# Software pipelining of the layernorm statistics in the preamble loop over batches

A Trainium2 kernel in raw Bass, reviewed for correctness before it was run.

## The reference

~~~python
import numpy as np
import jax
import jax.numpy as jnp
def _softmax(x, axis=-1):
    return jax.nn.softmax(x, axis=axis)
def _gelu(x):
    return jax.nn.gelu(x, approximate=True)
def _silu(x):
    return jax.nn.silu(x)
def _sigmoid(x):
    return jax.nn.sigmoid(x)
def _layernorm(x, axis=-1, eps=1e-05):
    m = jnp.mean(x, axis=axis, keepdims=True)
    v = jnp.var(x, axis=axis, keepdims=True)
    return (x - m) / jnp.sqrt(v + eps)
def _scatter_add(tgt, idx, src, axis=0):
    return tgt.at[idx].add(src)
def _segment_sum(src, seg, n):
    return jax.ops.segment_sum(src, seg, n)
kernel_name = 'mk_recurrent_d1_jaxref_r8_69c168'
def setup_inputs(seed: int=0):
    np.random.seed(seed)
    _w = jnp.asarray
    def _L0_attn_setup():
        import jax, jax.numpy as jnp
        import numpy as np
        DIM = 128
        HEADS = 16
        HEAD_DIM = DIM // HEADS
        B, S = (4, 512)
        key = jax.random.key(seed)
        ks = jax.random.split(key, 8)
        sc = 1.0 / np.sqrt(DIM)
        return {'x': jax.random.normal(ks[0], (B, S, DIM), dtype=jnp.float32), 'Wq': jax.random.normal(ks[1], (DIM, DIM), dtype=jnp.float32) * sc, 'Wk': jax.random.normal(ks[2], (DIM, DIM), dtype=jnp.float32) * sc, 'Wv': jax.random.normal(ks[3], (DIM, DIM), dtype=jnp.float32) * sc, 'Wp': jax.random.normal(ks[4], (DIM, DIM), dtype=jnp.float32) * sc, 'bp': jnp.zeros((DIM,), dtype=jnp.float32), 'conv_w': jax.random.normal(ks[5], (DIM, 3), dtype=jnp.float32) * (1.0 / np.sqrt(3.0)), 'conv_b': jnp.zeros((DIM,), dtype=jnp.float32)}
    _L0_attn_in = _L0_attn_setup()
    def _L0_ffn_setup():
        import jax, jax.numpy as jnp
        import numpy as np
        DIM = 128
        DEPTH = 6
        HEADS = 16
        DIM_HEAD = 64
        WINDOW = 32
        INNER = HEADS * DIM_HEAD
        DIM_INNER = int(DIM * 4 * 2 / 3)
        QK_SCALE = 8.0
        def shift_tokens(t):
            a, s = jnp.split(t, 2, -1)
            s = jnp.pad(s, ((0, 0), (1, 0), (0, 0)))[:, :-1]
            return jnp.concatenate([a, s], -1)
        def l2norm(t):
            return t / jnp.maximum(jnp.linalg.norm(t, axis=-1, keepdims=True), 1e-12)
        def rotate_half(x):
            x1, x2 = jnp.split(x, 2, -1)
            return jnp.concatenate([-x2, x1], -1)
        def rotary_tables(n):
            half = jnp.arange(0, DIM_HEAD, 2, dtype=jnp.float32)
            inv_freq = 1.0 / 10000.0 ** (half / DIM_HEAD)
            t = jnp.arange(n, dtype=jnp.float32)
            freqs = t[:, None] * inv_freq[None, :]
            freqs = jnp.concatenate([freqs, freqs], -1)
            base_scale = (half + 0.4 * DIM_HEAD) / (1.4 * DIM_HEAD)
            power = (t - n // 2) / (WINDOW // 2)
            scale = base_scale[None, :] ** power[:, None]
            scale = jnp.concatenate([scale, scale], -1)
            return (freqs, scale)
        def local_attention(q, k, v):
            b, h, n, d = q.shape
            w = WINDOW
            nw = n // w
            bq = q.reshape(b, h, nw, w, d)
            bk = k.reshape(b, h, nw, w, d)
            bv = v.reshape(b, h, nw, w, d)
            def look(t):
                p = jnp.pad(t, ((0, 0), (0, 0), (1, 0), (0, 0), (0, 0)))
                return jnp.concatenate([p[:, :, :nw], p[:, :, 1:]], axis=3)
            bk2, bv2 = (look(bk), look(bv))
            seq = jnp.arange(n).reshape(nw, w)
            seq_p = jnp.pad(seq, ((1, 0), (0, 0)), constant_values=-1)
            jt = jnp.concatenate([seq_p[:nw], seq_p[1:]], axis=1)
            it = seq[:, :, None]
            jb = jt[:, None, :]
            mask = (it < jb) | (it > jb + w) | (jb == -1)
            sim = jnp.einsum('bhwie,bhwje->bhwij', bq, bk2) * QK_SCALE
            sim = jnp.where(mask, -jnp.finfo(sim.dtype).max, sim)
            attn = jax.nn.softmax(sim, -1)
            out = jnp.einsum('bhwij,bhwje->bhwie', attn, bv2)
            return out.reshape(b, h, n, d)
        def attn_layer(x, Wqkv, qs, ksc, Wo):
            b, n, _ = x.shape
            qkv = x @ Wqkv
            q, k, v = jnp.split(qkv, 3, -1)
            sh = lambda t: t.reshape(b, n, HEADS, DIM_HEAD).transpose(0, 2, 1, 3)
            q, k, v = (sh(q), sh(k), sh(v))
            q = l2norm(q) * qs
            k = l2norm(k) * ksc
            freqs, scale = rotary_tables(n)
            cos, sin = (jnp.cos(freqs), jnp.sin(freqs))
            q = q * cos * scale + rotate_half(q) * sin * scale
            inv = 1.0 / scale
            k = k * cos * inv + rotate_half(k) * sin * inv
            out = local_attention(q, k, v)
            out = out.transpose(0, 2, 1, 3).reshape(b, n, INNER)
            return out @ Wo
        def ffn_layer(x, g, bln, W1, b1, W2, b2):
            mu = x.mean(-1, keepdims=True)
            var = ((x - mu) ** 2).mean(-1, keepdims=True)
            xn = (x - mu) / jnp.sqrt(var + 1e-05) * g + bln
            hg = xn @ W1 + b1
            a, gate = jnp.split(hg, 2, -1)
            return a * jax.nn.gelu(gate, approximate=False) @ W2 + b2
        key = jax.random.key(seed)
        ks = jax.random.split(key, 8)
        B, N = (2, 256)
        init = lambda k, shape: jax.random.normal(k, shape, jnp.float32) * 0.02
        return {'x': jax.random.normal(ks[0], (B, N, DIM), jnp.float32), 'Wqkv': init(ks[1], (DEPTH, DIM, 3 * INNER)), 'q_scale': jnp.ones((DEPTH, DIM_HEAD), jnp.float32), 'k_scale': jnp.ones((DEPTH, DIM_HEAD), jnp.float32), 'Wo': init(ks[2], (DEPTH, INNER, DIM)), 'ln_g': jnp.ones((DEPTH, DIM), jnp.float32), 'ln_b': jnp.zeros((DEPTH, DIM), jnp.float32), 'W1': init(ks[3], (DEPTH, DIM, 2 * DIM_INNER)), 'b1': jnp.zeros((DEPTH, 2 * DIM_INNER), jnp.float32), 'W2': init(ks[4], (DEPTH, DIM_INNER, DIM)), 'b2': jnp.zeros((DEPTH, DIM), jnp.float32)}
    _L0_ffn_in = _L0_ffn_setup()
    _d = {'L0_attn_x': _L0_attn_in['x'], 'L0_attn_Wq': _L0_attn_in['Wq'], 'L0_attn_Wk': _L0_attn_in['Wk'], 'L0_attn_Wv': _L0_attn_in['Wv'], 'L0_attn_Wp': _L0_attn_in['Wp'], 'L0_attn_bp': _L0_attn_in['bp'], 'L0_attn_conv_w': _L0_attn_in['conv_w'], 'L0_attn_conv_b': _L0_attn_in['conv_b'], 'L0_ffn_Wqkv': _L0_ffn_in['Wqkv'], 'L0_ffn_q_scale': _L0_ffn_in['q_scale'], 'L0_ffn_k_scale': _L0_ffn_in['k_scale'], 'L0_ffn_Wo': _L0_ffn_in['Wo'], 'L0_ffn_ln_g': _L0_ffn_in['ln_g'], 'L0_ffn_ln_b': _L0_ffn_in['ln_b'], 'L0_ffn_W1': _L0_ffn_in['W1'], 'L0_ffn_b1': _L0_ffn_in['b1'], 'L0_ffn_W2': _L0_ffn_in['W2'], 'L0_ffn_b2': _L0_ffn_in['b2']}
    _x0 = _d['L0_attn_x']
    _d['L0_attn_x'] = jax.random.normal(jax.random.fold_in(jax.random.key(seed), 1), (8, 256, 128), dtype=_x0.dtype)
    del _x0
    return _d
def reference(L0_attn_x, L0_attn_Wq, L0_attn_Wk, L0_attn_Wv, L0_attn_Wp, L0_attn_bp, L0_attn_conv_w, L0_attn_conv_b, L0_ffn_Wqkv, L0_ffn_q_scale, L0_ffn_k_scale, L0_ffn_Wo, L0_ffn_ln_g, L0_ffn_ln_b, L0_ffn_W1, L0_ffn_b1, L0_ffn_W2, L0_ffn_b2):
    def _L0_attn_ref(x, Wq, Wk, Wv, Wp, bp, conv_w, conv_b):
        import jax, jax.numpy as jnp
        import numpy as np
        DIM = 128
        HEADS = 16
        HEAD_DIM = DIM // HEADS
        B, S = (4, 512)
        b, s, d = x.shape
        def split_heads(t):
            return t.reshape(b, s, HEADS, HEAD_DIM).transpose(0, 2, 1, 3)
        q = split_heads(x @ Wq.T)
        k = split_heads(x @ Wk.T)
        v = split_heads(x @ Wv.T)
        q = jax.nn.elu(q) + 1.0
        k = jax.nn.elu(k) + 1.0
        kv_state = jnp.einsum('bhnd,bhne->bhde', k, v)
        k_state = k.sum(axis=2)
        attn_out = jnp.einsum('bhnd,bhde->bhne', q, kv_state)
        denom = jnp.maximum(jnp.einsum('bhnd,bhd->bhn', q, k_state), 1e-06)[..., None]
        attn_out = (attn_out / denom).transpose(0, 2, 1, 3).reshape(b, s, d)
        xp = jnp.pad(x, ((0, 0), (1, 1), (0, 0)))
        local = xp[:, :-2, :] * conv_w[:, 0] + xp[:, 1:-1, :] * conv_w[:, 1] + xp[:, 2:, :] * conv_w[:, 2] + conv_b
        return (attn_out + local) @ Wp.T + bp
    def _L0_ffn_ref(x, Wqkv, q_scale, k_scale, Wo, ln_g, ln_b, W1, b1, W2, b2):
        import jax, jax.numpy as jnp
        import numpy as np
        DIM = 128
        DEPTH = 6
        HEADS = 16
        DIM_HEAD = 64
        WINDOW = 32
        INNER = HEADS * DIM_HEAD
        DIM_INNER = int(DIM * 4 * 2 / 3)
        QK_SCALE = 8.0
        def shift_tokens(t):
            a, s = jnp.split(t, 2, -1)
            s = jnp.pad(s, ((0, 0), (1, 0), (0, 0)))[:, :-1]
            return jnp.concatenate([a, s], -1)
        def l2norm(t):
            return t / jnp.maximum(jnp.linalg.norm(t, axis=-1, keepdims=True), 1e-12)
        def rotate_half(x):
            x1, x2 = jnp.split(x, 2, -1)
            return jnp.concatenate([-x2, x1], -1)
        def rotary_tables(n):
            half = jnp.arange(0, DIM_HEAD, 2, dtype=jnp.float32)
            inv_freq = 1.0 / 10000.0 ** (half / DIM_HEAD)
            t = jnp.arange(n, dtype=jnp.float32)
            freqs = t[:, None] * inv_freq[None, :]
            freqs = jnp.concatenate([freqs, freqs], -1)
            base_scale = (half + 0.4 * DIM_HEAD) / (1.4 * DIM_HEAD)
            power = (t - n // 2) / (WINDOW // 2)
            scale = base_scale[None, :] ** power[:, None]
            scale = jnp.concatenate([scale, scale], -1)
            return (freqs, scale)
        def local_attention(q, k, v):
            b, h, n, d = q.shape
            w = WINDOW
            nw = n // w
            bq = q.reshape(b, h, nw, w, d)
            bk = k.reshape(b, h, nw, w, d)
            bv = v.reshape(b, h, nw, w, d)
            def look(t):
                p = jnp.pad(t, ((0, 0), (0, 0), (1, 0), (0, 0), (0, 0)))
                return jnp.concatenate([p[:, :, :nw], p[:, :, 1:]], axis=3)
            bk2, bv2 = (look(bk), look(bv))
            seq = jnp.arange(n).reshape(nw, w)
            seq_p = jnp.pad(seq, ((1, 0), (0, 0)), constant_values=-1)
            jt = jnp.concatenate([seq_p[:nw], seq_p[1:]], axis=1)
            it = seq[:, :, None]
            jb = jt[:, None, :]
            mask = (it < jb) | (it > jb + w) | (jb == -1)
            sim = jnp.einsum('bhwie,bhwje->bhwij', bq, bk2) * QK_SCALE
            sim = jnp.where(mask, -jnp.finfo(sim.dtype).max, sim)
            attn = jax.nn.softmax(sim, -1)
            out = jnp.einsum('bhwij,bhwje->bhwie', attn, bv2)
            return out.reshape(b, h, n, d)
        def attn_layer(x, Wqkv, qs, ksc, Wo):
            b, n, _ = x.shape
            qkv = x @ Wqkv
            q, k, v = jnp.split(qkv, 3, -1)
            sh = lambda t: t.reshape(b, n, HEADS, DIM_HEAD).transpose(0, 2, 1, 3)
            q, k, v = (sh(q), sh(k), sh(v))
            q = l2norm(q) * qs
            k = l2norm(k) * ksc
            freqs, scale = rotary_tables(n)
            cos, sin = (jnp.cos(freqs), jnp.sin(freqs))
            q = q * cos * scale + rotate_half(q) * sin * scale
            inv = 1.0 / scale
            k = k * cos * inv + rotate_half(k) * sin * inv
            out = local_attention(q, k, v)
            out = out.transpose(0, 2, 1, 3).reshape(b, n, INNER)
            return out @ Wo
        def ffn_layer(x, g, bln, W1, b1, W2, b2):
            mu = x.mean(-1, keepdims=True)
            var = ((x - mu) ** 2).mean(-1, keepdims=True)
            xn = (x - mu) / jnp.sqrt(var + 1e-05) * g + bln
            hg = xn @ W1 + b1
            a, gate = jnp.split(hg, 2, -1)
            return a * jax.nn.gelu(gate, approximate=False) @ W2 + b2
        for i in range(DEPTH):
            x = attn_layer(shift_tokens(x), Wqkv[i], q_scale[i], k_scale[i], Wo[i]) + x
            x = ffn_layer(shift_tokens(x), ln_g[i], ln_b[i], W1[i], b1[i], W2[i], b2[i]) + x
        return x
    x = L0_attn_x
    xn = _layernorm(x, axis=-1)
    s = _L0_attn_ref(xn, L0_attn_Wq, L0_attn_Wk, L0_attn_Wv, L0_attn_Wp, L0_attn_bp, L0_attn_conv_w, L0_attn_conv_b)
    g = _silu(_L0_ffn_ref(xn, L0_ffn_Wqkv, L0_ffn_q_scale, L0_ffn_k_scale, L0_ffn_Wo, L0_ffn_ln_g, L0_ffn_ln_b, L0_ffn_W1, L0_ffn_b1, L0_ffn_W2, L0_ffn_b2))
    x = x + s * g
    return x
_drawn_inputs = setup_inputs
def setup_inputs(seed=0):
    import zlib
    import numpy as np
    out = dict(_drawn_inputs(seed))
    spreads = {'L0_attn_bp': (0.0, 0.1),
     'L0_attn_conv_b': (0.0, 0.1),
     'L0_ffn_q_scale': (1.0, 0.6),
     'L0_ffn_k_scale': (1.0, 0.6),
     'L0_ffn_ln_g': (1.0, 0.6),
     'L0_ffn_ln_b': (0.0, 0.8),
     'L0_ffn_b1': (0.0, 0.8),
     'L0_ffn_b2': (0.0, 0.1)}
    factors = {'L0_attn_Wq': 6.454, 'L0_attn_Wk': 3.438, 'L0_ffn_W1': 3.175, 'L0_ffn_W2': 3.13}
    for name, (base, spread) in spreads.items():
        noise = np.random.default_rng([zlib.crc32(name.encode()), seed]).standard_normal(out[name].shape)
        drawn = base * np.exp(spread * noise) if base else spread * noise
        out[name] = jnp.asarray(drawn.astype(out[name].dtype))
    for name, factor in factors.items():
        out[name] = (out[name] * factor).astype(out[name].dtype)
    return out
~~~

## The kernel before

This version passed the check below.

Parts that the change does not touch are left out, as marked.

~~~python
from contextlib import ExitStack
import numpy as np
import concourse.bass as bass
from concourse import mybir
F32 = mybir.dt.float32
F32R = mybir.dt.float32r
BF16 = mybir.dt.bfloat16
ALU = mybir.AluOpType
ACT = mybir.ActivationFunctionType
AX = mybir.AxisListType.X
P = 128
BATCHES, TOKENS, DIM = 8, 256, 128
DEPTH, HEADS, HEAD, WINDOW = 6, 16, 64, 32
INNER = HEADS * HEAD
FF = DIM * 4 * 2 // 3
QK_SCALE = 8.0
ALL = BATCHES * TOKENS
TILES = TOKENS // P
OCTET = 8 * HEAD
PAIRS = OCTET // P
CHUNKS = INNER // P
UNITS = 4
STEPS = DEPTH * BATCHES
LAG = 3
SLICES = 8
SLICE = 3 * INNER // SLICES
FF_ROWS = [min(P, FF - P * i) for i in range((FF + P - 1) // P)]
FF_N = len(FF_ROWS)
MASKED = -1.0e30
SQ_SCALE = 2.0 ** 16
LN_EPS = 1e-5
LINEAR_HEAD = DIM // HEADS
PRE_DVE = ["center", "var", "newton_a", "newton_b", "rstd", "xn", "keep", "q_neg", "k_neg", "v_copy",
           "conv_mid", "conv_left", "conv_right", "q_feat", "k_feat", "kv_state", "k_state", "den",
           "den_inv", "attn", "mix"]
PRE_ACT = ["square", "ln", "rsqrt", "q_exp", "k_exp", "out"]
PRE_PE = ["mean", "var", "qkv", "state", "read", "out"]
def build(nc, x, wq, wk, wv, wp, bp, conv_w, conv_b, wqkv, q_scale, k_scale, wo, ln_g, ln_b, w1, b1, w2, b2,
          rotary, masks, eye, head_block, out):
    with ExitStack() as ctx:
        def sb(name, shape, dt=F32):
            return ctx.enter_context(nc.sbuf_tensor(name, shape, dt))
        def bank(name):
            return ctx.enter_context(nc.psum_tensor(name, [P, 512], F32))
        def sem(name):
            return ctx.enter_context(nc.semaphore(name))
        x_in = sb("x_in", [P, ALL])
        x_run = sb("x_run", [P, ALL])
        s_out = sb("s_out", [P, ALL])
        w_hi = sb("w_hi", [P, 2 * 3 * INNER], F32R)
        w_lo = sb("w_lo", [P, 2 * 3 * INNER], F32R)
        w_raw = sb("w_raw", [P, 2 * SLICE])
        wo_sb = sb("wo_sb", [P, CHUNKS, DIM])
        w1_sb = sb("w1_sb", [P, 2 * FF])
        w2_sb = sb("w2_sb", [P, FF_N, DIM])
        b1_sb = sb("b1_sb", [P, 2 * FF_N])
        b2_sb = sb("b2_sb", [P, 1])
        ln_sb = sb("ln_sb", [P, 2])
        table = sb("table", [P, DEPTH * 4 * TILES * HEAD])
        ident = sb("ident", [P, P])
        ident_b = sb("ident_b", [P, P], BF16)
        mask_b = sb("mask_b", [P, TILES, 512], BF16)
        mean_w = sb("mean_w", [P, P])
        xs_hi = sb("xs_hi", [P, TOKENS], F32R)
        xs_lo = sb("xs_lo", [P, TOKENS], F32R)
# ... lines 66 to 83 left out
        v_back = sb("v_back", [P, UNITS, OCTET])
        attn_t = sb("attn_t", [P, CHUNKS, TOKENS])
        x_mid = sb("x_mid", [P, 2 * TOKENS])
        xs = sb("xs", [P, TOKENS])
        xc = sb("xc", [P, TOKENS])
        lnt = sb("lnt", [P, 6, TOKENS])
        xn = sb("xn", [P, TOKENS])
        ff_a = sb("ff_a", [P, FF_N, TOKENS])
        ff_g = sb("ff_g", [P, FF_N, TOKENS])
        pre = qk_rot[:].rearrange("p a b c -> p (a b c)")
        wqt, wkvt, wpt = attn_t[:, 0, 0:P], attn_t[:, 1, :], attn_t[:, 2, 0:P]
        bp_sb, conv_sb, convb_sb = attn_t[:, 3, 0:1], attn_t[:, 3, 1:4], attn_t[:, 3, 4:5]
        block_sb = attn_t[:, 4, 0:P]
        ones = attn_t[:, 5, 0:P]
        qsc = attn_t[:, 6:8, :].rearrange("p a b -> p (a b)")
        ksc = prob[:, 0, 0:DEPTH * HEAD]
        rot_sb = squares[:, 0, 0:4 * TILES * HEAD]
        mask_f = qk[:, 0].rearrange("p a b -> p (a b)")
        ps_q, ps_k, ps_v, ps_qs, ps_tk, ps_po, ps_a, ps_f = (
            bank(n) for n in ("ps_q", "ps_k", "ps_v", "ps_qs", "ps_tk", "ps_po", "ps_a", "ps_f"))
        x_loaded, consts_loaded, raw_loaded, out_stored = sem("x_loaded"), sem("consts_loaded"), sem("raw_loaded"), sem("out_stored")
        wo_loaded, w1_loaded, w2_loaded, ln_loaded = (sem("wo_loaded_0"), sem("wo_loaded_1")), sem("w1_loaded"), sem("w2_loaded"), sem("ln_loaded")
        v_shifted = [sem(f"v_shifted_{j}") for j in range(UNITS)]
        memset_done, zeros_ready = sem("memset_done"), sem("zeros_ready")
        consts_ready, table_ready, w_split, w_rounded = sem("consts_ready"), sem("table_ready"), sem("w_split"), sem("w_rounded")
        pre_pe, pre_act, pre_dve = sem("pre_pe"), sem("pre_act"), sem("pre_dve")
        pool_passed = sem("pool_passed")
        x_ready, xs_rounded, xs_ready = sem("x_ready"), sem("xs_rounded"), sem("xs_ready")
        q_done, k_done, v_done = sem("q_done"), sem("k_done"), sem("v_done")
        tq_done, tk_done, pt_done, s_done, o_done = sem("tq_done"), sem("tk_done"), sem("pt_done"), sem("s_done"), sem("o_done")
        wo_half_done, wo_done, mean_done, var_done, ff1_done, ff2_done = sem("wo_half_done"), sem("wo_done"), sem("mean_done"), sem("var_done"), sem("ff1_done"), sem("ff2_done")
        q_squared, k_squared, v_copied, q_turned, k_turned, p_turned, exp_done, attn_copied = (
            sem(n) for n in ("q_squared", "k_squared", "v_copied", "q_turned", "k_turned", "p_turned", "exp_done", "attn_copied"))
        ssq_logged, rn_started, ln_squared, ln_logged, ln_started, ff1_copied, gelu_done, silu_exp = (
            sem(n) for n in ("ssq_logged", "rn_started", "ln_squared", "ln_logged", "ln_started", "ff1_copied", "gelu_done", "silu_exp"))
        q_scaled, k_scaled, ssq_done, ssq_clamped, rn_step, rnorm_done = (
            sem(n) for n in ("q_scaled", "k_scaled", "ssq_done", "ssq_clamped", "rn_step", "rnorm_done"))
        max_done, sub_done, sum_done, inv_done = sem("max_done"), sem("sub_done"), sem("sum_done"), sem("inv_done")
        xs_shifted, mid_done, centered, var_ready, ln_step, xn_ready, ff_mixed, final, final_step = (
            sem(n) for n in ("xs_shifted", "mid_done", "centered", "var_ready", "ln_step", "xn_ready", "ff_mixed", "final", "final_step"))
        q_added, k_added, q_normed, k_normed, p_normed = (
            sem(n) for n in ("q_added", "k_added", "q_normed", "k_normed", "p_normed"))
        CONSTS = 16 * 16
        def live(u):
            return not isinstance(u, int) or 0 <= u < UNITS * STEPS
        def live_batch(m):
            return not isinstance(m, int) or 0 <= m < STEPS
        def wait(eng, s, value):
            if not isinstance(value, int) or value > 0:
                eng.wait_ge(s, value)
        def columns(m):
            if isinstance(m, int):
                return slice(m % BATCHES * TOKENS, m % BATCHES * TOKENS + TOKENS)
# ... lines 137 to 139 left out
        def iterations(eng, body, last_layer_differs=False):
            for n in range(LAG):
                body(n)
            if last_layer_differs:
                with eng.Fori(LAG, (DEPTH - 1) * BATCHES) as n:
                    body(n)
                with eng.Fori((DEPTH - 1) * BATCHES, STEPS - 1) as n:
                    body(n, True)
                body(STEPS - 1)
            else:
# ... lines 150 to 163 left out
        def _(sp):
            for b in range(BATCHES):
                sp.dma_start(x_in[:, columns(b)], x[:, columns(b)]).then_inc(x_loaded, 16)
            for dst, src in ((rot_sb, rotary), (qsc[:, 0:DEPTH * HEAD], q_scale.partition_broadcast(P)),
                             (ksc, k_scale.partition_broadcast(P)), (wqt, wq), (wkvt[:, 0:P], wk),
                             (wkvt[:, P:2 * P], wv), (wpt, wp), (bp_sb, bp), (conv_sb, conv_w), (convb_sb, conv_b),
                             (block_sb, head_block), (ident[:], eye), (mask_f, masks)):
                sp.dma_start(dst, src).then_inc(consts_loaded, 16)
# ... lines 172 to 212 left out
            for k in range(2, SLICES):
                load_slice(k)
            def body(n, b=3, l=0, slices=True):
                if slices:
                    load_slice(n + SLICES)
# ... lines 218 to 243 left out
            for b in range(BATCHES):
                wait(sp, final, b + 1)
                sp.dma_start(out[:, columns(b)], s_out[:, columns(b)]).then_inc(out_stored, 16)
            sp.wait_ge(out_stored, 16 * BATCHES)
        @block.gpsimd
        def _(pool):
# ... lines 250 to 271 left out
            def split_slice(k):
# ... lines 273 to 278 left out
                passed()
                nc.gpsimd.tensor_tensor(w_lo[:, to], raw, w_hi[:, to].bitcast(F32), ALU.subtract).then_inc(w_split, 1)
            for k in range(SLICES):
                split_slice(k)
# ... lines 283 to 302 left out
                pool.wait_ge(gelu_done, m + 1)
                nc.gpsimd.tensor_tensor(ff_a[:], ff_a[:], ff_g[:], ALU.mult).then_inc(ff_mixed, 1)
            def body(n, last_layer=False):
                split = n < (DEPTH - 1) * BATCHES if isinstance(n, int) else not last_layer
                for j in range(UNITS):
                    u = UNITS * n + j
                    if live(u - 2):
                        divide(u - 2, j % 2)
                    if live(u):
                        add_halves(u, j % 2)
                    if j == 1 and live_batch(n - 3):
                        ff_gate(n - 3)
                    if j == 2 and split:
                        wait(pool, v_done, UNITS * n)
                        split_slice(n + SLICES)
                    if live(u):
                        normalise(u, j % 2)
            iterations(pool, body, last_layer_differs=True)
        @block.tensor
        def _(pe):
            def mm(o, lhs, rhs, start, stop, **kw):
                return nc.tensor.matmul(o, lhs, rhs, start=start, stop=stop, **kw)
            pe.wait_ge(x_loaded, 16 * BATCHES)
            pe.wait_ge(consts_ready, 1)
            pe.wait_ge(memset_done, 1)
            with pe.Fori(0, BATCHES) as b:
                def dve(step):
                    pe.wait_ge(pre_dve, b * len(PRE_DVE) + PRE_DVE.index(step) + 1)
                def act(step, ago=0):
                    pe.wait_ge(pre_act, b * len(PRE_ACT) + PRE_ACT.index(step) + 1)
                xn_b = pre[:, 0:TOKENS]
                mm(ps_q[:, 0:TOKENS], mean_w[:], x_in[:, columns(b)], True, True).then_inc(pre_pe, 1)
                act("square")
                mm(ps_k[:, 0:TOKENS], mean_w[:], pre[:, 512:768], True, True).then_inc(pre_pe, 1)
                dve("xn")
                mm(ps_qs[:, 0:TOKENS], wqt, xn_b, True, True)
                for t in range(TILES):
                    last = mm(ps_tk[:, 256 * t:256 * t + 256], pre[:, P * t:P * t + P], wkvt, True, True)
                last.then_inc(pre_pe, 1)
                dve("k_feat")
                kf = pre[:, 1024:1280]
                vf = pre[:, 1280:1536]
                for t in range(TILES):
                    mm(ps_v[:, 0:P], kf[:, P * t:P * t + P], vf[:, P * t:P * t + P], t == 0, t == TILES - 1)
                for t in range(TILES):
                    last = mm(ps_v[:, P:2 * P], kf[:, P * t:P * t + P], ones, t == 0, t == TILES - 1)
                last.then_inc(pre_pe, 1)
                dve("k_state")
                qf = pre[:, 768:1024]
                mm(ps_a[:, 0:TOKENS], lnt[:, 0, 0:P], qf, True, True)
                mm(ps_a[:, TOKENS:2 * TOKENS], lnt[:, 1, 0:P], qf, True, True).then_inc(pre_pe, 1)
                dve("mix")
                mm(ps_f[:, 0:TOKENS], wpt, lnt[:, 5, :], True, True).then_inc(pre_pe, 1)
                act("out")
            def turn_qk(u, i, s):
                ps, normed, read, done = ((ps_qs, q_normed, sub_done, tq_done), (ps_tk, k_normed, k_turned, tk_done))[i]
                wait(pe, read, u)
                pe.wait_ge(normed, u + 1)
                for c in range(PAIRS):
                    last = nc.tensor.transpose(ps[:, P * c:P * c + P], qk[:, s, i, P * c:P * c + P], ident[:])
                last.then_inc(done, 1)
            def turn_p(u, s):
                wait(pe, attn_copied, u)
                pe.wait_ge(p_normed, u + 1)
                for c in range(PAIRS):
                    last = nc.tensor.transpose(ps_po[:, P * c:P * c + P], prob[:, s, P * c:P * c + P], ident[:])
                last.then_inc(pt_done, 1)
            def project(n, j, i, ps, free, done):
                u = UNITS * n + j
                octet, tile = j // 2, j % 2
                if j == 0 and i == 0:
                    pe.wait_ge(xs_ready, n + 1)
                    pe.wait_ge(w_split, n // BATCHES * SLICES + SLICES)
                wait(pe, free, u)
                toks = slice(P * tile, P * tile + P)
                cols = span(n // BATCHES % 2 * (3 * INNER) + i * INNER + octet * OCTET, OCTET)
                mm(ps[:], xs_hi[:, toks], w_hi[:, cols], True, False)
                mm(ps[:], xs_hi[:, toks], w_lo[:, cols], False, False)
                mm(ps[:], xs_lo[:, toks], w_hi[:, cols], False, True).then_inc(done, 1)
            def scores(u, j, s):
                octet, tile = j // 2, j % 2
                pe.wait_ge(q_turned, u + 1)
                pe.wait_ge(k_turned, u + 1)
                mm(ps_qs[:], ident_b[:], mask_b[:, tile, :], True, True)
                for odd in range(2):
                    for c in range(PAIRS):
                        for half in range(2):
                            w = 2 * half + odd
                            g = 2 * c + half
                            last = mm(ps_qs[64 * odd:64 * odd + 64, 64 * g:64 * g + 64],
                                      q_bd[:, s, 4 * c + w].rearrange("p a b -> p (a b)"),
                                      k_t[:, octet, c, WINDOW * (4 * tile + w):WINDOW * (4 * tile + w) + 64],
                                      False, True, skip_group_check=True)
                last.then_inc(s_done, 1)
            def values(u, n, j, s):
                pe.wait_ge(p_turned, u + 1)
                pe.wait_ge(v_shifted[j], (n + 1) * (32 if j % 2 else 16))
                for head in range(2):
                    for c in range(PAIRS):
                        for odd in range(2):
                            v = v_own if odd else v_back
                            o = ps_po[64 * head:64 * head + 64, P * c:P * c + P].rearrange(
                                "p (h o q) -> p h o q", h=2, o=2)[:, :, odd, :]
                            last = mm(o, v[:, j, 64 * (2 * c + head):64 * (2 * c + head) + 64],
                                      p_bd[:, s, 4 * c + 2 * odd + head].rearrange("p a b -> p (a b)"), True, True,
                                      skip_group_check=True)
                last.then_inc(o_done, 1)
            def out_projection(m, h):
# ... lines 411 to 414 left out
                for c in range(CHUNKS // 2):
                    c += h * CHUNKS // 2
                    last = mm(ps_a[:, 0:TOKENS], wo_sb[:, c, :], attn_t[:, c, :], c == 0, c == CHUNKS - 1)
                last.then_inc((wo_half_done, wo_done)[h], 1)
            def ln_mean(m):
                pe.wait_ge(xs_shifted, 2 * m + 2)
                mm(ps_a[:, TOKENS:2 * TOKENS], mean_w[:], xs[:], True, True).then_inc(mean_done, 1)
            def ln_variance(m):
                pe.wait_ge(ln_squared, m + 1)
                wait(pe, ff1_copied, FF_N * m)
                mm(ps_f[:, 0:TOKENS], mean_w[:], lnt[:, 0, :], True, True).then_inc(var_done, 1)
            def ff_up(m, i):
                rows = FF_ROWS[i]
# ... lines 428 to 431 left out
                else:
                    pe.wait_ge(ff1_copied, FF_N * m + i)
                mm(ps_f[0:rows, 0:TOKENS], w1_sb[:, P * i:P * i + rows], xn[:], True, True)
                mm(ps_f[0:rows, TOKENS:2 * TOKENS], w1_sb[:, FF + P * i:FF + P * i + rows], xn[:], True, True
                   ).then_inc(ff1_done, 1)
            def ff_down(m):
# ... lines 438 to 441 left out
                for i, rows in enumerate(FF_ROWS):
                    last = mm(ps_f[:, 0:TOKENS], w2_sb[0:rows, i, :], ff_a[0:rows, i, :], i == 0, i == FF_N - 1)
                last.then_inc(ff2_done, 1)
            def body(n):
                for j in range(UNITS):
                    u = UNITS * n + j
                    for i, ps, free, done in ((0, ps_q, q_squared, q_done), (1, ps_k, k_squared, k_done)):
                        if live(u):
                            project(n, j, i, ps, free, done)
# ... lines 451 to 455 left out
                            ff_down(n - 3)
                        if i == 0 and j == 3 and live_batch(n - 2):
                            ff_up(n - 2, 1)
                        if live(u - 1):
                            turn_qk(u - 1, i, (j - 1) % 2)
                    if live(u):
                        project(n, j, 2, ps_v, v_copied, v_done)
                    if live(u - 2):
                        turn_p(u - 2, j % 2)
                    if j == 1 and live_batch(n - 1):
                        out_projection(n - 1, 0)
                    if live(u - 1):
                        scores(u - 1, (j - 1) % UNITS, (j - 1) % 2)
                    if j == 0 and live_batch(n - 3):
                        ff_up(n - 3, 2)
                    if j == 2 and live_batch(n - 2):
                        ff_up(n - 2, 0)
                    if j == 3 and live_batch(n - 1):
                        out_projection(n - 1, 1)
                    if live(u - 2):
                        values(u - 2, n if j >= 2 else n - 1, (j - 2) % UNITS, j % 2)
            iterations(pe, body)
        @block.scalar
        def _(act):
            nc.scalar.preload_act_table_set("natural_log_exp_and_others")
            with act.Fori(0, BATCHES) as b:
                def dve(step):
                    act.wait_ge(pre_dve, b * len(PRE_DVE) + PRE_DVE.index(step) + 1)
                def own(step):
                    act.wait_ge(pre_act, b * len(PRE_ACT) + PRE_ACT.index(step) + 1)
                dve("center")
                nc.scalar.activation(pre[:, 512:768], pre[:, 256:512], ACT.Square).then_inc(pre_act, 1)
                dve("var")
                nc.scalar.activation(lnt[:, 2, :], lnt[:, 3, :], ACT.Ln).then_inc(pre_act, 1)
                own("ln")
                nc.scalar.activation(lnt[:, 4, :], lnt[:, 2, :], ACT.Exp, scale=-0.5).then_inc(pre_act, 1)
                dve("q_neg")
                nc.scalar.activation(pre[:, 1536:1792], pre[:, 1536:1792], ACT.Exp).then_inc(pre_act, 1)
                dve("k_neg")
                nc.scalar.activation(pre[:, 1792:2048], pre[:, 1792:2048], ACT.Exp).then_inc(pre_act, 1)
                act.wait_ge(pre_pe, (b + 1) * len(PRE_PE))
                nc.scalar.activation(s_out[:, columns(b)], ps_f[:, 0:TOKENS], ACT.Identity,
                                     bias=bp_sb).then_inc(pre_act, 1)
            def copy(o, i):
                return nc.scalar.copy(o, i)
            def squares_of(u, i, s):
                wait(act, ssq_done, 2 * (u - 2) + i + 1)
                act.wait_ge((q_scaled, k_scaled)[i], u + 1)
                nc.scalar.activation(squares[:, s, OCTET * i:OCTET * i + OCTET], (ps_q, ps_k)[i][:], ACT.Square
                                     ).then_inc((q_squared, k_squared)[i], 1)
            def keep_v(u, j):
                wait(act, o_done, u - 2)
                act.wait_ge(v_done, u + 1)
                copy(v_own[:, j, :], ps_v[:]).then_inc(v_copied, 1)
            def keep_turned(u, j, s):
                octet, tile = j // 2, j % 2
                wait(act, s_done, u - 1)
                act.wait_ge(tq_done, u + 1)
                for h in range(2):
                    rows = slice(64 * h, 64 * h + 64)
                    last = copy(q_bd[rows, s, :, h, :], ps_qs[rows, :].rearrange("p (g q) -> p g q", q=WINDOW))
                last.then_inc(q_turned, 1)
                act.wait_ge(tk_done, u + 1)
                copy(k_t[:, octet, :, WINDOW + P * tile:WINDOW + P * tile + P],
                     ps_tk[:].rearrange("p (c t) -> p c t", t=P)).then_inc(k_turned, 1)
            def keep_p(u, s):
                wait(act, o_done, u - 1)
                act.wait_ge(pt_done, u + 1)
# ... lines 524 to 538 left out
            def ln_square(m):
                act.wait_ge(centered, m + 1)
                nc.scalar.activation(lnt[:, 0, :], xc[:], ACT.Square).then_inc(ln_squared, 1)
            def ln_start(m):
                act.wait_ge(var_ready, m + 1)
# ... lines 544 to 546 left out
            def ff_copy(m, i):
                rows = FF_ROWS[i]
                act.wait_ge(ff1_done, FF_N * m + i + 1)
                if i == 0:
                    wait(act, ff2_done, m)
                    act.wait_ge(w1_loaded, m // BATCHES * 32 + 32)
                nc.scalar.activation(ff_a[0:rows, i, :], ps_f[0:rows, 0:TOKENS], ACT.Identity,
                                     bias=b1_sb[0:rows, i:i + 1])
                nc.scalar.activation(ff_g[0:rows, i, :], ps_f[0:rows, TOKENS:2 * TOKENS], ACT.Identity,
                                     bias=b1_sb[0:rows, FF_N + i:FF_N + i + 1]).then_inc(ff1_copied, 1)
            def gelu(m):
                act.wait_ge(ff1_copied, FF_N * (m + 1))
                nc.scalar.activation(ff_g[:].rearrange("p a b -> p (a b)"),
                                     ff_g[:].rearrange("p a b -> p (a b)"), ACT.Gelu).then_inc(gelu_done, 1)
            def silu_start(b):
                act.wait_ge(x_ready, STEPS + b + 1)
                nc.scalar.activation(silu_e[:, columns(b)], x_run[:, columns(b)],
                                     ACT.Exp, scale=-1.0).then_inc(silu_exp, 1)
            def body(n):
# ... lines 566 to 589 left out
                    if live(u - 1):
                        act.wait_ge(sub_done, u)
                        nc.scalar.activation(prob[:, (j - 1) % 2, :], prob[:, (j - 1) % 2, :], ACT.Exp,
                                             scale=QK_SCALE).then_inc(exp_done, 1)
                    if live(u):
                        keep_v(u, j)
                    if live(u - 2):
                        keep_attention(u - 2, n if j >= 2 else n - 1, (j - 2) % UNITS)
                    if j == 0 and live_batch(n - 3):
                        gelu(n - 3)
                    for b in silu_at(n, j):
                        silu_start(b)
            iterations(act, body)
        @block.vector
        def _(dve):
            V = nc.vector
            V.memset(mean_w[:], 1.0 / P)
            V.memset(ones, 1.0)
            V.memset(xs_hi[64:P, 0:1].bitcast(F32), 0.0)
            V.memset(xs_lo[64:P, 0:1].bitcast(F32), 0.0)
            V.memset(xs[64:P, 0:1], 0.0).then_inc(memset_done, 1)
            dve.wait_ge(consts_loaded, 16 * 13)
            V.tensor_copy(ident_b[:], ident[:])
            V.tensor_copy(mask_b[:].rearrange("p a b -> p (a b)"), mask_f).then_inc(consts_ready, 1)
            dve.wait_ge(x_loaded, 16 * BATCHES)
            with dve.Fori(0, BATCHES) as b:
                def step(name, ins):
                    ins.then_inc(pre_dve, 1)
                def own(name):
                    dve.wait_ge(pre_dve, b * len(PRE_DVE) + PRE_DVE.index(name) + 1)
                def pe(name):
                    dve.wait_ge(pre_pe, b * len(PRE_PE) + PRE_PE.index(name) + 1)
                def act(name):
                    dve.wait_ge(pre_act, b * len(PRE_ACT) + PRE_ACT.index(name) + 1)
                xn_b, xc_b = pre[:, 0:256], pre[:, 256:512]
                q_f, k_f, v_f = pre[:, 768:1024], pre[:, 1024:1280], pre[:, 1280:1536]
                q_e, k_e = pre[:, 1536:1792], pre[:, 1792:2048]
                kv = ps_tk[:].rearrange("p (t c) -> p t c", t=TILES)
                def tiled(t):
                    return t.rearrange("p (t c) -> p t c", t=TILES)
                var, r0 = lnt[:, 3, :], lnt[:, 4, :]
                pe("mean")
                step("center", V.tensor_tensor(xc_b, x_in[:, columns(b)], ps_q[:, 0:TOKENS], ALU.subtract))
                pe("var")
                step("var", V.tensor_scalar(var, ps_k[:, 0:TOKENS], LN_EPS, None, ALU.add))
                act("rsqrt")
                own("var")
                step("newton_a", V.scalar_tensor_tensor(out=lnt[:, 2, :], in0=var, scalar=-0.5, in1=r0,
                                                        op0=ALU.mult, op1=ALU.mult))
                own("newton_a")
                step("newton_b", V.tensor_tensor(lnt[:, 5, :], lnt[:, 2, :], r0, ALU.mult))
                own("newton_b")
                step("rstd", V.scalar_tensor_tensor(out=lnt[:, 2, :], in0=lnt[:, 5, :], scalar=1.5, in1=r0,
                                                    op0=ALU.add, op1=ALU.mult))
                own("rstd")
                step("xn", V.tensor_tensor(xn_b, xc_b, lnt[:, 2, :], ALU.mult))
                own("xn")
                step("keep", V.tensor_copy(x_run[:, columns(b)], xn_b))
                pe("qkv")
                step("q_neg", V.tensor_scalar(q_e, ps_qs[:, 0:TOKENS], 0.0, None, ALU.min))
                step("k_neg", V.tensor_scalar(tiled(k_e), kv[:, :, 0:P], 0.0, None, ALU.min))
                step("v_copy", V.tensor_copy(tiled(v_f), kv[:, :, P:2 * P]))
                mix = lnt[:, 2, :]
                step("conv_mid", V.tensor_scalar(mix, xn_b, conv_sb[:, 1:2], convb_sb, ALU.mult, ALU.add))
                own("conv_mid")
                step("conv_left", V.scalar_tensor_tensor(out=mix[:, 1:TOKENS], in0=xn_b[:, 0:TOKENS - 1],
                                                         scalar=conv_sb[:, 0:1], in1=mix[:, 1:TOKENS],
                                                         op0=ALU.mult, op1=ALU.add))
                own("conv_left")
                step("conv_right", V.scalar_tensor_tensor(out=mix[:, 0:TOKENS - 1], in0=xn_b[:, 1:TOKENS],
                                                          scalar=conv_sb[:, 2:3], in1=mix[:, 0:TOKENS - 1],
                                                          op0=ALU.mult, op1=ALU.add))
                act("q_exp")
                step("q_feat", V.scalar_tensor_tensor(out=q_f, in0=ps_qs[:, 0:TOKENS], scalar=0.0, in1=q_e,
                                                      op0=ALU.max, op1=ALU.add))
                act("k_exp")
                step("k_feat", V.scalar_tensor_tensor(out=tiled(k_f), in0=kv[:, :, 0:P], scalar=0.0, in1=tiled(k_e),
                                                      op0=ALU.max, op1=ALU.add))
                pe("state")
                step("kv_state", V.tensor_tensor(lnt[:, 0, 0:P], ps_v[:, 0:P], block_sb, ALU.mult))
                step("k_state", V.tensor_tensor(lnt[:, 1, 0:P], ps_v[:, P:2 * P], block_sb, ALU.mult))
                pe("read")
                step("den", V.tensor_scalar(lnt[:, 3, :], ps_a[:, TOKENS:2 * TOKENS], 1e-6, None, ALU.max))
                own("den")
                step("den_inv", V.reciprocal(lnt[:, 4, :], lnt[:, 3, :]))
                own("den_inv")
                step("attn", V.tensor_tensor(lnt[:, 3, :], ps_a[:, 0:TOKENS], lnt[:, 4, :], ALU.mult))
                own("attn")
                own("conv_right")
                step("mix", V.tensor_tensor(lnt[:, 5, :], lnt[:, 3, :], mix, ALU.add))
                dve.wait_ge(pre_act, (b + 1) * len(PRE_ACT))
            V.sem_inc(x_ready, BATCHES)
            def heads(t):
                return t.rearrange("p (h d) -> p h d", d=HEAD)
            def halves(t):
                return t.rearrange("p (h a c) -> p h a c", a=2, c=HEAD // 2)
            def round_x(n):
                dve.wait_ge(x_ready, n + 1)
                wait(dve, v_done, UNITS * n)
                b = n % BATCHES * TOKENS
                low, high = slice(0, TOKENS), slice(1, TOKENS)
                V.tensor_copy(xs_hi[0:64, low], x_run[0:64, span(b, TOKENS)])
                V.tensor_copy(xs_hi[64:P, high], x_run[64:P, span(b, TOKENS - 1)]).then_inc(xs_rounded, 1)
                dve.wait_ge(xs_rounded, n + 1)
                V.tensor_tensor(xs_lo[0:64, low], x_run[0:64, span(b, TOKENS)], xs_hi[0:64, low].bitcast(F32), ALU.subtract)
                V.tensor_tensor(xs_lo[64:P, high], x_run[64:P, span(b, TOKENS - 1)],
                                xs_hi[64:P, high].bitcast(F32), ALU.subtract).then_inc(xs_ready, 1)
            def rotate(n, j):
                u = UNITS * n + j
                s = j % 2
                tile = j % 2
                wait(dve, tk_done, u - 1)
                for i, ps, done, scaled, added in ((0, ps_q, q_done, q_scaled, q_added),
                                                   (1, ps_k, k_done, k_scaled, k_added)):
                    wait(dve, added, u - 1)
                    dve.wait_ge(done, u + 1)
# ... lines 706 to 735 left out
            def less_max(u, s):
                dve.wait_ge(max_done, u + 1)
                wait(dve, pt_done, u - 1)
                V.tensor_tensor(heads(prob[:, s, :]), heads(ps_qs[:]),
                                row_max[:, s, :].unsqueeze(2).to_broadcast([P, 8, HEAD]),
                                ALU.subtract).then_inc(sub_done, 1)
            def sums(u, s):
                dve.wait_ge(exp_done, u + 1)
# ... lines 744 to 754 left out
            def keep_mid(m):
                V.tensor_tensor(x_mid[:, span(m % 2 * TOKENS, TOKENS)], x_run[:, columns(m)],
                                ps_a[:, 0:TOKENS], ALU.add).then_inc(mid_done, 1)
            def ln_center(m):
                dve.wait_ge(mean_done, m + 1)
                dve.wait_ge(xs_shifted, 2 * m + 2)
                V.tensor_tensor(xc[:], xs[:], ps_a[:, TOKENS:2 * TOKENS], ALU.subtract).then_inc(centered, 1)
            def ln_var(m):
                dve.wait_ge(var_done, m + 1)
                V.tensor_scalar(lnt[:, 1, :], ps_f[:, 0:TOKENS], LN_EPS, -0.5, ALU.add, ALU.mult).then_inc(var_ready, 1)
            def ln_refine(m):
                dve.wait_ge(ln_started, m + 1)
# ... lines 767 to 775 left out
            def ln_scale(m):
                dve.wait_ge(ln_step, 4 * m + 4)
                wait(dve, ff1_done, FF_N * m)
                dve.wait_ge(ln_loaded, m // BATCHES * 32 + 32)
                V.tensor_scalar(xn[:], lnt[:, 4, :], ln_sb[:, 0:1], ln_sb[:, 1:2], ALU.mult, ALU.add).then_inc(xn_ready, 1)
            def after_ff(m):
                dve.wait_ge(ff2_done, m + 1)
                dve.wait_ge(w2_loaded, m // BATCHES * 32 + 32)
                V.scalar_tensor_tensor(out=x_run[:, columns(m)], in0=ps_f[:, 0:TOKENS], scalar=b2_sb[:, 0:1],
                                       in1=x_mid[:, span(m % 2 * TOKENS, TOKENS)], op0=ALU.add, op1=ALU.add).then_inc(x_ready, 1)
            def silu(b):
                c = columns(b)
                e = silu_e[:, c]
                dve.wait_ge(silu_exp, b + 1)
# ... lines 790 to 794 left out
                dve.wait_ge(final_step, 4 * b + 3)
                V.tensor_tensor(e, e, s_out[:, c], ALU.mult).then_inc(final_step, 1)
                dve.wait_ge(final_step, 4 * b + 4)
                V.tensor_tensor(s_out[:, c], e, x_in[:, c], ALU.add).then_inc(final, 1)
            def body(n):
                for j in range(UNITS):
# ... lines 801 to 870 left out
def kernel(**inputs):
# ... lines 872 to 896 left out
    aps = [nc.dram_tensor("in_" + k, v.shape, mybir.dt.from_np(v.dtype), kind="ExternalInput").ap()
           for k, v in arrays.items()]
    out = nc.dram_tensor("out", (P, ALL), F32, kind="ExternalOutput").ap()
# ... lines 900 to 904 left out
~~~

## The change

The preamble runs the input layernorm and the linear-attention branch once per batch on the tensor, scalar and vector engines. The change moves the start of each batch's layernorm (mean, centring, squaring, variance) into the previous batch's trip, where those engines would otherwise wait on the attention chain. Batch 0's start is issued before the loop, and four new semaphores count these stages separately from the per-trip step lists. The final projection's copy to `s_out` no longer signals, and the vector engine ends a trip on its own last step.

~~~diff
--- before.py
+++ after.py
@@ -29,13 +29,13 @@
 MASKED = -1.0e30
 SQ_SCALE = 2.0 ** 16
 LN_EPS = 1e-5
 LINEAR_HEAD = DIM // HEADS
-PRE_DVE = ["center", "var", "newton_a", "newton_b", "rstd", "xn", "keep", "q_neg", "k_neg", "v_copy",
+PRE_DVE = ["var", "newton_a", "newton_b", "rstd", "xn", "keep", "q_neg", "k_neg", "v_copy",
            "conv_mid", "conv_left", "conv_right", "q_feat", "k_feat", "kv_state", "k_state", "den",
            "den_inv", "attn", "mix"]
-PRE_ACT = ["square", "ln", "rsqrt", "q_exp", "k_exp", "out"]
-PRE_PE = ["mean", "var", "qkv", "state", "read", "out"]
+PRE_ACT = ["ln", "rsqrt", "q_exp", "k_exp"]
+PRE_PE = ["qkv", "state", "read", "out"]
 def build(nc, x, wq, wk, wv, wp, bp, conv_w, conv_b, wqkv, q_scale, k_scale, wo, ln_g, ln_b, w1, b1, w2, b2,
           rotary, masks, eye, head_block, out):
     with ExitStack() as ctx:
         def sb(name, shape, dt=F32):
@@ -105,8 +105,10 @@
         wo_loaded, w1_loaded, w2_loaded, ln_loaded = (sem("wo_loaded_0"), sem("wo_loaded_1")), sem("w1_loaded"), sem("w2_loaded"), sem("ln_loaded")
         v_shifted = [sem(f"v_shifted_{j}") for j in range(UNITS)]
         memset_done, zeros_ready = sem("memset_done"), sem("zeros_ready")
         consts_ready, table_ready, w_split, w_rounded = sem("consts_ready"), sem("table_ready"), sem("w_split"), sem("w_rounded")
+        pre_mean, pre_centered, pre_squared, pre_var = (
+            sem(n) for n in ("pre_mean", "pre_centered", "pre_squared", "pre_var"))
         pre_pe, pre_act, pre_dve = sem("pre_pe"), sem("pre_act"), sem("pre_dve")
         pool_passed = sem("pool_passed")
         x_ready, xs_rounded, xs_ready = sem("x_ready"), sem("xs_rounded"), sem("xs_ready")
         q_done, k_done, v_done = sem("q_done"), sem("k_done"), sem("v_done")
@@ -324,17 +326,19 @@
                 return nc.tensor.matmul(o, lhs, rhs, start=start, stop=stop, **kw)
             pe.wait_ge(x_loaded, 16 * BATCHES)
             pe.wait_ge(consts_ready, 1)
             pe.wait_ge(memset_done, 1)
+            def pre_mean_of(b):
+                mm(ps_q[:, 0:TOKENS], mean_w[:], x_in[:, columns(b)], True, True).then_inc(pre_mean, 1)
+            def pre_var_of(b):
+                pe.wait_ge(pre_squared, b + 1)
+                mm(ps_k[:, 0:TOKENS], mean_w[:], pre[:, 512:768], True, True).then_inc(pre_var, 1)
+            pre_mean_of(0)
+            pre_var_of(0)
             with pe.Fori(0, BATCHES) as b:
                 def dve(step):
                     pe.wait_ge(pre_dve, b * len(PRE_DVE) + PRE_DVE.index(step) + 1)
-                def act(step, ago=0):
-                    pe.wait_ge(pre_act, b * len(PRE_ACT) + PRE_ACT.index(step) + 1)
                 xn_b = pre[:, 0:TOKENS]
-                mm(ps_q[:, 0:TOKENS], mean_w[:], x_in[:, columns(b)], True, True).then_inc(pre_pe, 1)
-                act("square")
-                mm(ps_k[:, 0:TOKENS], mean_w[:], pre[:, 512:768], True, True).then_inc(pre_pe, 1)
                 dve("xn")
                 mm(ps_qs[:, 0:TOKENS], wqt, xn_b, True, True)
                 for t in range(TILES):
                     last = mm(ps_tk[:, 256 * t:256 * t + 256], pre[:, P * t:P * t + P], wkvt, True, True)
@@ -346,15 +350,16 @@
                     mm(ps_v[:, 0:P], kf[:, P * t:P * t + P], vf[:, P * t:P * t + P], t == 0, t == TILES - 1)
                 for t in range(TILES):
                     last = mm(ps_v[:, P:2 * P], kf[:, P * t:P * t + P], ones, t == 0, t == TILES - 1)
                 last.then_inc(pre_pe, 1)
+                pre_mean_of(b + 1)
                 dve("k_state")
                 qf = pre[:, 768:1024]
                 mm(ps_a[:, 0:TOKENS], lnt[:, 0, 0:P], qf, True, True)
                 mm(ps_a[:, TOKENS:2 * TOKENS], lnt[:, 1, 0:P], qf, True, True).then_inc(pre_pe, 1)
+                pre_var_of(b + 1)
                 dve("mix")
                 mm(ps_f[:, 0:TOKENS], wpt, lnt[:, 5, :], True, True).then_inc(pre_pe, 1)
-                act("out")
             def turn_qk(u, i, s):
                 ps, normed, read, done = ((ps_qs, q_normed, sub_done, tq_done), (ps_tk, k_normed, k_turned, tk_done))[i]
                 wait(pe, read, u)
                 pe.wait_ge(normed, u + 1)
@@ -477,26 +482,30 @@
             iterations(pe, body)
         @block.scalar
         def _(act):
             nc.scalar.preload_act_table_set("natural_log_exp_and_others")
+            def linear_out(b):
+                act.wait_ge(pre_pe, (b + 1) * len(PRE_PE))
+                nc.scalar.activation(s_out[:, columns(b)], ps_f[:, 0:TOKENS], ACT.Identity, bias=bp_sb)
+            def pre_square(b):
+                act.wait_ge(pre_centered, b + 1)
+                nc.scalar.activation(pre[:, 512:768], pre[:, 256:512], ACT.Square).then_inc(pre_squared, 1)
+            pre_square(0)
             with act.Fori(0, BATCHES) as b:
                 def dve(step):
                     act.wait_ge(pre_dve, b * len(PRE_DVE) + PRE_DVE.index(step) + 1)
                 def own(step):
                     act.wait_ge(pre_act, b * len(PRE_ACT) + PRE_ACT.index(step) + 1)
-                dve("center")
-                nc.scalar.activation(pre[:, 512:768], pre[:, 256:512], ACT.Square).then_inc(pre_act, 1)
                 dve("var")
                 nc.scalar.activation(lnt[:, 2, :], lnt[:, 3, :], ACT.Ln).then_inc(pre_act, 1)
                 own("ln")
                 nc.scalar.activation(lnt[:, 4, :], lnt[:, 2, :], ACT.Exp, scale=-0.5).then_inc(pre_act, 1)
                 dve("q_neg")
                 nc.scalar.activation(pre[:, 1536:1792], pre[:, 1536:1792], ACT.Exp).then_inc(pre_act, 1)
                 dve("k_neg")
                 nc.scalar.activation(pre[:, 1792:2048], pre[:, 1792:2048], ACT.Exp).then_inc(pre_act, 1)
-                act.wait_ge(pre_pe, (b + 1) * len(PRE_PE))
-                nc.scalar.activation(s_out[:, columns(b)], ps_f[:, 0:TOKENS], ACT.Identity,
-                                     bias=bp_sb).then_inc(pre_act, 1)
+                pre_square(b + 1)
+                linear_out(b)
             def copy(o, i):
                 return nc.scalar.copy(o, i)
             def squares_of(u, i, s):
                 wait(act, ssq_done, 2 * (u - 2) + i + 1)
@@ -611,8 +620,12 @@
             dve.wait_ge(consts_loaded, 16 * 13)
             V.tensor_copy(ident_b[:], ident[:])
             V.tensor_copy(mask_b[:].rearrange("p a b -> p (a b)"), mask_f).then_inc(consts_ready, 1)
             dve.wait_ge(x_loaded, 16 * BATCHES)
+            def pre_center(b):
+                dve.wait_ge(pre_mean, b + 1)
+                V.tensor_tensor(pre[:, 256:512], x_in[:, columns(b)], ps_q[:, 0:TOKENS], ALU.subtract).then_inc(pre_centered, 1)
+            pre_center(0)
             with dve.Fori(0, BATCHES) as b:
                 def step(name, ins):
                     ins.then_inc(pre_dve, 1)
                 def own(name):
@@ -627,11 +640,9 @@
                 kv = ps_tk[:].rearrange("p (t c) -> p t c", t=TILES)
                 def tiled(t):
                     return t.rearrange("p (t c) -> p t c", t=TILES)
                 var, r0 = lnt[:, 3, :], lnt[:, 4, :]
-                pe("mean")
-                step("center", V.tensor_tensor(xc_b, x_in[:, columns(b)], ps_q[:, 0:TOKENS], ALU.subtract))
-                pe("var")
+                dve.wait_ge(pre_var, b + 1)
                 step("var", V.tensor_scalar(var, ps_k[:, 0:TOKENS], LN_EPS, None, ALU.add))
                 act("rsqrt")
                 own("var")
                 step("newton_a", V.scalar_tensor_tensor(out=lnt[:, 2, :], in0=var, scalar=-0.5, in1=r0,
@@ -667,8 +678,9 @@
                                                       op0=ALU.max, op1=ALU.add))
                 pe("state")
                 step("kv_state", V.tensor_tensor(lnt[:, 0, 0:P], ps_v[:, 0:P], block_sb, ALU.mult))
                 step("k_state", V.tensor_tensor(lnt[:, 1, 0:P], ps_v[:, P:2 * P], block_sb, ALU.mult))
+                pre_center(b + 1)
                 pe("read")
                 step("den", V.tensor_scalar(lnt[:, 3, :], ps_a[:, TOKENS:2 * TOKENS], 1e-6, None, ALU.max))
                 own("den")
                 step("den_inv", V.reciprocal(lnt[:, 4, :], lnt[:, 3, :]))
@@ -676,9 +688,9 @@
                 step("attn", V.tensor_tensor(lnt[:, 3, :], ps_a[:, 0:TOKENS], lnt[:, 4, :], ALU.mult))
                 own("attn")
                 own("conv_right")
                 step("mix", V.tensor_tensor(lnt[:, 5, :], lnt[:, 3, :], mix, ALU.add))
-                dve.wait_ge(pre_act, (b + 1) * len(PRE_ACT))
+                own("mix")
             V.sem_inc(x_ready, BATCHES)
             def heads(t):
                 return t.rearrange("p (h d) -> p h d", d=HEAD)
             def halves(t):
~~~

## The check

The check is the build for the chip, then a run in the instruction-level simulator with its race detector on. The run must end, and the outputs must be finite and agree with the reference within bounds. The ways it can end:

A. it passes
B. a data race: two accesses to the same memory (SBUF, PSUM or DRAM) that nothing orders, a PSUM bank conflict among them
C. a semaphore race: a wait that different increments can meet, or an increment or clear that is not ordered with a wait and can change what the wait sees
D. deadlock or hang: instructions wait on each other for ever, whether the build finds the cycle, the simulator stops, or the run times out
E. NaN or inf turns up in an output or on the way
F. wrong values: finite, but they differ from the reference by more than the check allows
G. a read of memory that was never written or still holds another tile's data, or an access out of bounds
H. the build refuses the kernel: no space, an operand or instruction that the hardware rules do not allow, or a check of the builder such as low-precision accumulation
I. the chip stops the program with an error

## The review, before the run

**Step counts.** `PRE_DVE` now has 20 names, `PRE_ACT` 4 and `PRE_PE` 4. The increments per trip match in number and order: DVE `var` to `mix`; ACT ln, rsqrt, q_exp, k_exp; PE qkv, state, read, out. The four new semaphores each have one producer. Each gets one increment before the loop and eight inside it, ending at 9. DVE waits on `pre_var` only up to 8, so the ninth increment is unused and harmless.

**Deadlock.** In trip b, `pre_mean_of(b + 1)` waits on nothing new. DVE `pre_center(b + 1)` follows it, then ACT `pre_square(b + 1)`, then PE `pre_var_of(b + 1)`. DVE's `pe("read")` needs the read matmuls, which PE issues before `pre_var_of`. ACT issues `pre_square(b + 1)` before it blocks in `linear_out(b)`. No cycle.

**ps_q.** `pre_mean_of(b + 1)` overwrites what `pre_center(b)` read. PE already passed `pre_squared >= b + 1`, which follows `pre_centered`. Safe.

**ps_k.** `pre_var_of(b + 1)` comes after PE waited for `xn` of b, which counts past `var`, the only reader. Safe.

**pre[256:512].** `pre_center(b + 1)` overwrites it after `own("xn")` and after the `pre_var` wait, which covers ACT's square. The later read by `xn` is ordered through centred, squared and var. Safe.

**pre[512:768].** ACT's square for b+1 follows `dve("var")` of b, which follows PE's variance read. Safe.

**lnt[:, 5] after the removed DVE wait.** PE's out matmul of b reads it and `newton_b` of b+1 writes it. `own("mix")` does not cover that read. `newton_b` does wait for rsqrt of b+1. ACT issues that after `linear_out(b)`, whose `act.wait_ge(pre_pe, (b + 1) * len(PRE_PE))` covers the out matmul. Ordered.

**lnt[:, 2], [:, 3], [:, 4].** The last readers, `attn` and `mix`, finish before `own("mix")`. `var` of b+1 and ACT's Ln and Exp come after that. lnt 0 and 1 are covered by `pe("read")`.

**ps_f after the removed `act("out")`.** PE's out of b+1 waits for `mix` of b+1, which follows rsqrt of b+1, which follows `linear_out(b)` in ACT order. `linear_out` carries no increment, so this rests on a later ACT completion implying an earlier one. The version that passed relies on the same thing in `ff_copy`, whose first activation has no increment, and in `keep_turned`.

**The surplus ninth round, b + 1 = 8.** `columns` reduces modulo `BATCHES` in its visible branch. The hidden symbolic branch must do the same, because `columns(m)` already serves m up to 47 on a 2048-column tile. So it reads batch 0 of `x_in`, in bounds. It writes `ps_q`, `ps_k` and pre[256:768], which is part of `qk_rot`. The first main-loop write there is DVE `rotate`, after `q_done`. PE sets that after `pre_var_of(8)`, which itself waited for the last square. `project` overwrites `ps_q` and `ps_k` on the same engine with start=True, and DVE's read of `ps_q` is already ordered before it. Safe.

**Leaving the loop earlier.** `x_ready` can now rise before `linear_out(7)` ends. `round_x(0)` touches only `xs_hi`, `xs_lo` and `x_run`, and `own("mix")` covers the `keep` copies. The first new write to `ps_f` waits for `ln_squared`, an ACT instruction after `linear_out(7)`. `bp_sb` lies in `attn_t`, which ACT overwrites later, after waiting for `o_done`; PE raises that after its wait on ACT's `p_turned`, which follows `linear_out(7)`. `s_out` is next read after `silu_exp`, also from ACT.

**Start-up.** `mean_w` is behind `memset_done`; `x_in` is behind `x_loaded` on both PE and DVE. No column is read before it is written. Arithmetic is unchanged, and there are four more semaphores.

**Least trusted.** The increment-free `linear_out`, together with `own("mix")` replacing the wait on ACT: `lnt[:, 5]` and `ps_f` are now protected only indirectly. A left-out line that used `pre_act` as "preamble finished" would also be weaker.

Chances: A 88%, B 6%, C 1%, D 1%, E 0.5%, F 1.5%, G 1%, H 1%, I 0%.

Forecast: A

## The result

The version passed the check.

## An earlier try

An earlier version of this change failed with a data race:

~~~text
RaceCondition: Single-core race (core 0)
WRITE(lnt) without proper synchronization with prior op READ(lnt) which is DVE instruction #29, but this WRITE is only synchronized with DVE instructions through #28.
Prior Instruction I-3063 : DVE TensorTensor wait:S[pre_dve]>=R[DVE_tmp_3060] out=[dt.float32@lnt_set+1280:[[1536, 128], [1, 256]]] in=[dt.float32@lnt_set+768:[[1536, 128], [1, 256]], dt.float32@lnt_set+512:[[1536, 128], [1, 256]]] op=AluOpType.add  update:S[pre_dve]++1
Current Instruction I-2975 : DVE TensorScalarPtr wait:S[pre_var]>=R[DVE_tmp_2972] out=[dt.float32@lnt_set+768:[[1536, 128], [1, 256]]] in=[dt.float32@ps_k_set:[[512, 128], [1, 256]], 0.00001] op0=AluOpType.add reverse0=False op1=AluOpType.bypass reverse1=False apply_transpose=False is_tensor_scalar_addr=False is_scalar_tensor_tensor=False is_tensor_tensor_scan=False negate_second_output=False  update:S[pre_dve]++1
~~~

From that version to this one:

~~~diff
--- before.py
+++ after.py
@@ -683,18 +683,19 @@
                 pe("read")
                 step("den", V.tensor_scalar(lnt[:, 3, :], ps_a[:, TOKENS:2 * TOKENS], 1e-6, None, ALU.max))
                 own("den")
                 step("den_inv", V.reciprocal(lnt[:, 4, :], lnt[:, 3, :]))
                 own("den_inv")
                 step("attn", V.tensor_tensor(lnt[:, 3, :], ps_a[:, 0:TOKENS], lnt[:, 4, :], ALU.mult))
                 own("attn")
                 own("conv_right")
                 step("mix", V.tensor_tensor(lnt[:, 5, :], lnt[:, 3, :], mix, ALU.add))
+                own("mix")
             V.sem_inc(x_ready, BATCHES)
             def heads(t):
                 return t.rearrange("p (h d) -> p h d", d=HEAD)
             def halves(t):
                 return t.rearrange("p (h a c) -> p h a c", a=2, c=HEAD // 2)
             def round_x(n):
                 dve.wait_ge(x_ready, n + 1)
                 wait(dve, v_done, UNITS * n)
                 b = n % BATCHES * TOKENS
~~~

## Why

The change removes `dve.wait_ge(pre_act, (b + 1) * len(PRE_ACT))` from the end of the vector engine's trip. That wait reached through ACT's `out` step and PE's final matmul back to `mix`, so it also held the next trip's `var` behind `mix`. Once the next batch's variance is computed early, `dve.wait_ge(pre_var, b + 1)` no longer does this. PE issues `pre_var_of(b + 1)` before `dve("mix")`.

**lnt[:, 3], the place that decided the earlier try.** `mix` reads slot 3 (element offset 768 = 3 × 256) and the next trip's `var` writes it. The earlier try had no `own("mix")`, and the detector named this pair.

The visible vector instructions, waits left out and counted from 1, are 5 memsets, 2 copies, `pre_center(0)` as 8, `var` as 9, `k_state` as 24, `pre_center(1)` as 25, `attn` as 28 and `mix` as 29. So "#29" fits `mix` of trip 0, and "through #28" is what `own("attn")` gives. `var` stands earlier in the loop body, so the write belongs to trip 1. The only difference from that try is the line `own("mix")`, and with it the check passes. Program order on one engine did not satisfy the detector.

**lnt[:, 2].** `mix` also reads this slot, and ACT's next `Ln` writes it. That `Ln` waits for `dve("var")`, and `var` now follows `own("mix")`.

**lnt[:, 5].** PE's final matmul reads it and the next trip's `newton_b` writes it. `own("mix")` does not cover PE's read. `act("rsqrt")` does, because ACT reaches that step only after `linear_out(b)` has waited `act.wait_ge(pre_pe, (b + 1) * len(PRE_PE))`.

**ps_f.** `linear_out(b)` reads it without an increment. Inside the loop PE overwrites it only after the next `mix`, which depends on ACT's next `rsqrt`, a later instruction on the same engine. The detector accepted this chain.

**ps_q, ps_k and pre[256:768].** The next mean follows PE's wait on `pre_squared`, so the last centring has read `ps_q`. The next variance follows `dve("xn")`, so `var` has read `ps_k`. `pre_center(b + 1)` follows `own("xn")` and the `pre_var` wait, so the centred data has been used by `xn` and by the square. The next square follows `dve("var")`, so PE has read the old square.

**Order across engines.** PE places `pre_var_of(b + 1)` before its final matmul, and ACT places `pre_square(b + 1)` before `linear_out(b)`. If ACT's two lines were swapped, ACT would wait in `linear_out(b)` for PE's final matmul. PE would be standing earlier, in `pre_var_of(b + 1)`, waiting for a square that ACT had not reached. That is a deadlock (not run).

**Counts.** The lists have 20, 4 and 4 names, and each trip makes as many increments. Had `"out"` stayed in `PRE_ACT`, `own("ln")` in trip 1 would wait for 6 with 5 increments made, and ACT would stop (not run). Each new semaphore ends at 9; the waits inside the loop on the first three reach 9, and DVE's on `pre_var` reaches 8.

**The ninth round.** `b + 1 = 8` does work that nothing uses. Its column address goes through a branch of `columns` that is left out. The pass shows that it caused no failure, not which columns it read.

The message of the earlier try names one race. It does not show whether `lnt[:, 2]` or any other pair would also have been reported.

## On a chip

No run on a chip is shown, and neither is any timing, so the gain from the overlap is open. The un-incremented `linear_out` leans on a later ACT completion implying an earlier one; the Trainium skill's PSUM page calls the ScalarE queue strict FIFO, which fits this but speaks of the queue's order, not of completion, and nothing shown tests it on silicon.

## The review in hindsight

The forecast was right. The deciding step was "The last readers, `attn` and `mix`, finish before `own("mix")`. `var` of b+1 and ACT's Ln and Exp come after that." The earlier try shows that exactly this wait separates failure from success.

There is one flaw of emphasis. The review's least-trusted place was the increment-free `linear_out` together with `own("mix")`, argued through `lnt[:, 5]` and `ps_f`. What it said of those two was right: it routes them through rsqrt, not through `own("mix")`. The buffer that decided the earlier try is `lnt[:, 3]`, and it shared two sentences with slots 2 and 4, without the reason a wait is needed between two instructions of one engine.

The deadlock paragraph named the right fact, that ACT issues the next square before it blocks in `linear_out(b)`. The review marked the symbolic branch of `columns` as hidden and inferred its behaviour from its other use, which is a fair limit.

## What to carry to other kernels

When a wait at the end of a loop trip is removed, list every access that it ordered through other engines, including the engine's own last reads against its own first writes in the next trip. Here the removed wait on ACT had also ordered `mix` before the next `var`, and the race detector rejected the loop until the engine waited on its own last step. When a stage is moved into the previous trip, check again what its completion semaphore proves: it can now be raised before the tail of the trip it used to follow.
